# A change to a kernel

A Trainium2 kernel in raw Bass. Each change is traced through the code before it is run; then its result is given, and at the end why.

## The inputs

From the reference program:

~~~python
kernel_name = 'mk_metaformer_d4_conv_nhwc384_r4_c60a18'
~~~

The reference program's inputs, by name, type and shape:

~~~text
x: float32 [16, 16, 16, 96]
L0_conv_Wqkv: float32 [96, 288]
L0_conv_bqkv: float32 [288]
L0_conv_Wm: float32 [96, 96]
L0_conv_bm: float32 [96]
L0_conv_rel_table: float32 [49, 3]
L0_ffn_W1: float32 [384, 96]
L0_ffn_b1: float32 [384]
L0_ffn_W2: float32 [96, 384]
L0_ffn_b2: float32 [96]
L1_conv_w_qkv: float32 [96, 288]
L1_conv_w_out: float32 [96, 96]
L1_conv_b_out: float32 [96]
L1_ffn_gate_w: float32 [96, 4]
L1_ffn_gate_b: float32 [4]
L1_ffn_w1: float32 [4, 96, 384]
L1_ffn_b1: float32 [4, 384]
L1_ffn_w2: float32 [4, 384, 96]
L1_ffn_b2: float32 [4, 96]
L2_conv_w_pw1: float32 [96, 192]
L2_conv_star_scale: float32 [1]
L2_conv_star_bias: float32 [1]
L2_conv_w1: float32 [2, 8, 24, 24]
L2_conv_b1: float32 [2, 8, 24]
L2_conv_w2: float32 [2, 8, 24, 24]
L2_conv_b2: float32 [2, 8, 24]
L2_conv_w_pw2: float32 [192, 96]
L2_ffn_gate_w: float32 [96, 4]
L2_ffn_gate_b: float32 [4]
L2_ffn_w1: float32 [4, 96, 384]
L2_ffn_b1: float32 [4, 384]
L2_ffn_w2: float32 [4, 384, 96]
L2_ffn_b2: float32 [4, 96]
L3_conv_pwconv1_w: float32 [96, 192]
L3_conv_act1_scale: float32 [1]
L3_conv_act1_bias: float32 [1]
L3_conv_fc1_w: float32 [96, 24]
L3_conv_mlp_scale: float32 [1]
L3_conv_mlp_bias: float32 [1]
L3_conv_fc2_w: float32 [24, 768]
L3_conv_complex_weights: float32 [14, 8, 4, 2]
L3_conv_pwconv2_w: float32 [192, 96]
L3_ffn_gate_w: float32 [96, 4]
L3_ffn_gate_b: float32 [4]
L3_ffn_w1: float32 [4, 96, 384]
L3_ffn_b1: float32 [4, 384]
L3_ffn_w2: float32 [4, 384, 96]
L3_ffn_b2: float32 [4, 96]
~~~

## The kernel

This version passes the check below. Parts that the changes do not touch are left out, as marked.

~~~python
import numpy as np
import concourse.bass as bass
from concourse import mybir
from contextlib import ExitStack
F32 = mybir.dt.float32
F32R = mybir.dt.float32r
ALU = mybir.AluOpType
ACT = mybir.ActivationFunctionType
AX = mybir.AxisListType
P = 128
IMGS, HW, C = 16, 16, 96
TOK = IMGS * HW * HW
TILES = TOK // P
GT = 4
GROUPS = TILES // GT
GTOK = GT * P
HEADS, DH = 3, 32
QSCALE = DH ** -0.5
HID, EXP = 384, 4
CH = HID // P
CK = EXP * CH
# ... lines 22 to 24 left out
NF = 4
# ... lines 26 to 29 left out
FT = 6
# ... lines 31 to 35 left out
def program(nc, a, out):
    ctx = ExitStack()
    with ctx:
        def sb(name, shape, dt=F32):
            return ctx.enter_context(nc.sbuf_tensor(name, shape, dt))
        def sem(name):
            return ctx.enter_context(nc.semaphore(name))
        PS = ctx.enter_context(nc.psum_tensor("PS", [P, 8, 512], F32))
        def bank(i, n=512, rows=P):
            return PS[0:rows, i, 0:n]
        TB = bank(7, 512, C)
# ... lines 47 to 59 left out
        XH = [sb(f"XH{i}", [P, GTOK], F32R) for i in range(2)]
        XL = [sb(f"XL{i}", [P, GTOK], F32R) for i in range(2)]
        raw = sb("raw", [P, EXP * HID])
# ... lines 63 to 70 left out
        qT = sb("qT", [P, GTOK])
# ... lines 72 to 75 left out
        PT = sb("PT", [P, HEADS, GTOK])
        sm = sb("sm", [P, HEADS * GT])
        rc = sb("rc", [P, HEADS * GT])
        OT = sb("OT", [C + 1, GTOK])
# ... lines 80 to 85 left out
        gsum = sb("gsum", [P, 8])
        gsum2 = sb("gsum2", [P, 8])
        sg2 = sb("sg2", [P, CH * C])
        gmean = sb("gmean", [P, 16])
# ... lines 90 to 97 stand in the diff
        qe = sb("qe", [P, 2])
        qr = sb("qr", [P, 2])
        qs = sb("qs", [P, 2])
        ql = sb("ql", [P, 2, 2])
        Y2 = sb("Y2", [P, FT, C])
# ... lines 103 to 109 stand in the diff
        GB = PF[:].rearrange("p h t j -> p (h t j)")[:, 0:GT * EXP * C].rearrange("p (t e c) -> p t e c", t=GT, e=EXP)
        H = [sb(f"H{i}", [P, CK, GTOK]) for i in range(2)]
        tie = sb("tie", [P, 2, EXP, EXP])
        smx = sb("smx", [P, GT])
# ... lines 114 to 124 left out
        PWr = [sb(f"PWr{i}", [C, w]) for i, w in enumerate((2 * P, MED))]
        PWh = [sb(f"PWh{i}", [C, w], F32R) for i, w in enumerate((2 * P, MED))]
        PWl = [sb(f"PWl{i}", [C, w], F32R) for i, w in enumerate((2 * P, MED))]
        PO = [sb(f"PO{i}", [P, 2, C]) for i in range(2)]
        SBc = [sb(f"SBc{i}", [P, 2]) for i in range(2)]
        BL, BK, BR = 8, 24, 32
# ... lines 131 to 170 left out
        xin, x_first, watt, wffn, wmoe, wfft = (sem(n) for n in ("xin", "x_first", "watt", "wffn", "wmoe", "wfft"))
        ms_p, ms_v, ones_v, split_v = (sem(n) for n in ("ms_p", "ms_v", "ones_v", "split_v"))
        bias_pe, bias_v = sem("bias_pe"), sem("bias_v")
        wt_pe, wt_v, wm_s = sem("wt_pe"), sem("wt_v"), sem("wm_s")
        st_v, ag_p, xn_p = (sem(n) for n in ("st_v", "ag_p", "xn_p"))
        tp_pe, hi_a, lo_v, xt_used = (sem(n) for n in ("tp_pe", "hi_a", "lo_v", "xt_used"))
        xu = [sem(f"x_updated{i}") for i in range(8)]
        q_pe, k_pe, q_a, k_a, v_a, s_pe, sc_r, sc_a, mx_v, sub_v, exp_a = (
            sem(n) for n in ("q_pe", "k_pe", "q_a", "k_a", "v_a", "s_pe", "sc_r", "sc_a", "mx_v", "sub_v", "exp_a"))
        ptp_pe, pt_a, pt_v, tr_v, pv_pe, sum_v, rcp_v, nrm_v, ot_a, wo_pe = (
            sem(n) for n in ("ptp_pe", "pt_a", "pt_v", "tr_v", "pv_pe", "sum_v", "rcp_v", "nrm_v", "ot_a", "wo_pe"))
        ft_pe, fh_a, fl_v, fu_pe, y1_a, ab_v, gm1_v, gm2_v, g1_pe, g2_pe = (
            sem(n) for n in ("ft_pe", "fh_a", "fl_v", "fu_pe", "y1_a", "ab_v", "gm1_v", "gm2_v", "g1_pe", "g2_pe"))
        qs1_v, qs2_v = sem("qs1_v"), sem("qs2_v")
        fst_v, fag_p, fxn_p = (sem(n) for n in ("fst_v", "fag_p", "fxn_p"))
# ... lines 186 to 192 stand in the diff
        cw_pe, cw_a, w_pe, prod_v, y_p, pool_v, f1_pe, rt_a, rt_v, f2_pe, rt_pe, rt_x, le_a = (
            sem(n) for n in ("cw_pe", "cw_a", "w_pe", "prod_v", "y_p", "pool_v", "f1_pe", "rt_a", "rt_v", "f2_pe",
                             "rt_pe", "rt_x", "le_a"))
        cw_v, rt_h, sq_v = sem("cw_v"), sem("rt_h"), sem("sq_v")
        stored, rt_m, gb_p, pad_v = (sem(n) for n in ("stored", "rt_m", "gb_p", "pad_v"))
        block = ctx.enter_context(nc.Block())
        EW, MW = (4, 14, 18), 8
# ... lines 200 to 207 left out
        def walk(eng, body, first, lo, hi, last):
            for g in range(first, lo):
                body(g, g % 2)
            with eng.Fori(0, (hi + 1 - lo) // 2) as pair:
                body(2 * pair + lo, lo % 2)
                body(2 * pair + (lo + 1), 1 - lo % 2)
            for g in range(hi + 1, last + 1):
# ... lines 215 to 220 left out
        def attention_walk(eng, body):
            walk(eng, body, -2, 1, 4, GROUPS - 1)
        def moe_walk(eng, body):
            walk(eng, body, -1, 1, 4, GROUPS - 1)
        def mixer_walk(eng, body):
            walk(eng, body, -1, 1, 4, GROUPS - 1)
        PREPS = {0: 7, 2: 9, 3: 9, 4: 9, 5: 9, 6: 9, 7: 7}
        EPS = {0: EPS_C, 2: EPS_C, 3: EPS_T, 4: EPS_C, 5: EPS_T, 6: EPS_C, 7: EPS_T}
        def eps_of(phase, n):
            return EPS[phase + 1] if isinstance(n, int) and n >= GROUPS else EPS[phase]
        @block.sync
        def _(sp):
            with nc.allow_non_contiguous_dma(reason="small weights"):
                n = TILES // 4
                for i in range(4):
                    sp.dma_start(X[:, i * n * C:(i + 1) * n * C].rearrange("p (i c) -> p i c", c=C),
                                 a["x"][i * n * P:(i + 1) * n * P, :].rearrange("(i p) c -> p i c", p=P))\
                      .then_inc(xin if i else x_first, 16)
                sp.dma_start(w1raw[:], a["L0_ffn_W1"].rearrange("(c p) i -> p c i", p=P)).then_inc(wffn, 16)
# ... lines 240 to 255 stand in the diff
                        sp.dma_start(M2[x][:], a[nx + "_w2"].rearrange("e (c p) d -> p (e c) d", p=P)).then_inc(wmoe, 16)
                    sp.dma_start(tie[:], a["k_tie"]).then_inc(wfft, 16)
                    sp.dma_start(FDFT[:], a["k_dft"]).then_inc(wfft, 16)
                    sp.dma_start(GDFT[0:C], a["k_idft"]).then_inc(wfft, 16)
                    sp.dma_start(RB[:], a["k_bicubic"]).then_inc(wfft, 16)
                    sp.wait_ge(ms_p, 5)
                    for l, (w, nc_) in enumerate((("w_pw1", "L2_conv"), ("pwconv1_w", "L3_conv"))):
                        w2 = a["L2_conv_w_pw2" if l == 0 else "L3_conv_pwconv2_w"]
                        if l == 0:
                            sp.dma_start(PWr[l][:].rearrange("i (b k) -> i b k", b=BL)[:, :, 0:BK],
                                         a[f"{nc_}_{w}"].rearrange("i (b k) -> i b k", b=BL)).then_inc(wfft, 16)
                            for b in range(4):
                                sp.dma_start(PO[l][b * BR:b * BR + BK, :, :],
                                             w2.rearrange("(c b k) o -> b k c o", c=2, b=4)[b]).then_inc(wfft, 16)
                        else:
                            sp.dma_start(PWr[l][:], a[f"{nc_}_{w}"]).then_inc(wfft, 16)
                            sp.dma_start(PO[l][0:C], w2.rearrange("(k p) c -> p k c", p=C)).then_inc(wfft, 16)
                        sc, bi = ("star_scale", "star_bias") if l == 0 else ("act1_scale", "act1_bias")
                        sp.dma_start(SBc[l][:, 0:1], a[f"{nc_}_{sc}"].partition_broadcast(P)).then_inc(wfft, 16)
                        sp.dma_start(SBc[l][:, 1:2], a[f"{nc_}_{bi}"].partition_broadcast(P)).then_inc(wfft, 16)
                    for l in range(2):
                        w, b = a[f"L2_conv_w{l + 1}"], a[f"L2_conv_b{l + 1}"]
                        for k in range(2):
                            for r in range(2):
                                for o in range(2):
                                    rows, cols = (slice(64 * x + BR * k, 64 * x + BR * k + BK) for x in (r, o))
                                    sp.dma_start(BW[l][rows, :, cols],
                                                 w[int(r != o)].rearrange("(q k) i o -> k i q o", k=2)[k]).then_inc(wfft, 16)
                                sp.dma_start(BB[l][64 * r + BR * k:64 * r + BR * k + BK, :],
                                             b[r].rearrange("(q k) i -> k i q", k=2)[k]).then_inc(wfft, 16)
                    sp.dma_start(cwx[:], a["L3_conv_complex_weights"].rearrange("h w f r -> (h w) (f r)")).then_inc(wfft, 16)
                    sp.dma_start(fc1[:], a["L3_conv_fc1_w"]).then_inc(wfft, 16)
# ... lines 288 to 293 stand in the diff
                             X[:, g * GT * C:(g + 1) * GT * C].rearrange("p (i c) -> p i c", c=C)).then_inc(stored, 16)
            sp.wait_ge(stored, 16 * GROUPS)
        @block.gpsimd
        def _(pool):
# ... lines 298 to 301 left out
            def normalise(m, eps, n, have, part, x, xn, turned, done):
                def rows(v):
                    return v[:, 0:n].unsqueeze(2).to_broadcast([P, n, C])
                x = x.rearrange("p (t c) -> p t c", t=n)
                pool.wait_ge(have, m + 1)
                pool.tensor_tensor(msum[:, 0:n], stats[:, 0:n, 1], stats[:, 0:n, 4], ALU.add)
                pool.tensor_tensor(mdif[:, 0:n], stats[:, 0:n, 1], stats[:, 0:n, 4], ALU.subtract)
                pool.tensor_tensor(m2[:, 0:n], stats[:, 0:n, 2], stats[:, 0:n, 5], ALU.add).then_inc(part, 1)
# ... lines 310 to 312 left out
                pool.tensor_scalar(m2[:, 0:n], m2[:, 0:n], 1.0 / C, eps, ALU.mult, ALU.add).then_inc(part, 1)
# ... lines 314 to 316 left out
                pool.tensor_tensor(xn, x, rows(mean), ALU.subtract).then_inc(part, 1)
                pool.wait_ge(part, 6 * m + 3)
                pool.tensor_tensor(ve[:, 0:n], ve[:, 0:n], m2[:, 0:n], ALU.add).then_inc(part, 1)
# ... lines 320 to 322 left out
                pool.tensor_tensor(xn, xn, rows(rs), ALU.mult).then_inc(done, 1)
# ... lines 324 to 331 left out
            def moe(phase, k, e):
                def body(g, p):
                    if has(g, 0):
                        pool.wait_ge(gate_v, NGV * (8 * e + g) + 4)
# ... lines 336 to 339 left out
                    if has(g, 0):
                        b, n = 8 * e + g, 3 * (8 * e + g)
                        pool.wait_ge(gate_v, NGV * b + NGV)
                        pool.tensor_tensor(GB, G[:].unsqueeze(3).to_broadcast([P, GT, EXP, C]),
                                           B2[e][:].unsqueeze(1).to_broadcast([P, GT, EXP, C]), ALU.mult).then_inc(gb_p, 1)
                        pool.wait_ge(gb_p, n + 1)
                        pool.tensor_tensor(GB[:, :, 0:2, :], GB[:, :, 0:2, :], GB[:, :, 2:4, :], ALU.add).then_inc(gb_p, 1)
                        pool.wait_ge(gb_p, n + 2)
                        pool.tensor_tensor(GB[:, :, 0, :], GB[:, :, 0, :], GB[:, :, 1, :], ALU.add).then_inc(gb_p, 1)
# ... lines 349 to 351 left out
                        pool.tensor_tensor(x, x, GB[:, :, 0, :], ALU.add).then_inc(xu[phase], 1)
# ... lines 353 to 362 left out
            def mixer3(g, p):
                if has(g, 0):
                    for n, j in enumerate(BY_IMAGE):
                        pool.wait_ge(prod_v, 3 * (4 * g + n) + 3)
                        pool.wait_ge(pp_pe, 16 + 2 * g)
                        pool.tensor_tensor(OU[0:C, j // 2, j % 2, :], MA[:, j, :, :].rearrange("p r n -> p (r n)"),
                                           MB[:, j, :, :].rearrange("p r n -> p (r n)"), ALU.add).then_inc(y_p, 1)
# ... lines 370 to 381 left out
            pool.memset(PF[:], 0.0).then_inc(ms_p, 1)
            attention(0, 0)
            for q in range(FG):
                normalise(q, EPS_T, FT, fst_v, fag_p, X[:, q * FT * C:(q + 1) * FT * C], FX, ft_pe, fxn_p)
# ... lines 386 to 392 stand in the diff
            mixer_walk(pool, mixer3)
            moe(7, 6, 2)
        @block.scalar
        def _(act):
            with nc.allow_non_contiguous_dma(reason="small weights"):
                act.dma_start(ident[:], a["k_ident"]).then_inc(watt, 16)
                act.dma_start(raw[0:C, 0:3 * C], a["L0_conv_Wqkv"]).then_inc(watt, 16)
                act.wait_ge(ms_v, 1)
                act.dma_start(raw[C:C + 1, 0:3 * C], a["L0_conv_bqkv"].rearrange("(a n) -> a n", a=1)).then_inc(watt, 16)
# ... lines 402 to 405 left out
                act.dma_start(raw[0:C, 3 * C:6 * C], a["L1_conv_w_qkv"]).then_inc(watt, 16)
# ... lines 407 to 410 left out
            def prep_hi(m, p):
                act.wait_ge(tp_pe, m + 1)
                after(act, xt_used, m - 1)
                act.activation(XH[p][0:C, :], TB, ACT.Copy).then_inc(hi_a, 1)
# ... lines 415 to 418 left out
            def attention(phase, ka):
                bs = 32 if ka == 0 else 64
                def body(g, p):
# ... lines 422 to 424 left out
                    if has(g, 1) and ka == 1:
                        act.wait_ge(s_pe, n + 2)
                        after(act, nrm_v, n + 1)
                        rows = slice(0, bs)
                        S = PS[rows, 3:6, :].rearrange("p h (t j) -> p h t j", t=GT)[:, :, :, rows]
                        act.activation(SC[rows, :, :, 0:bs], S, ACT.Copy).then_inc(sc_a, 1)
                    if has(g, 0) and ka == 1:
                        after(act, pv_pe, n)
                        for h in range(2):
                            act.wait_ge(ptp_pe, 3 * g + h + 1)
                            act.activation(PT[:, h, :], bank(h), ACT.Copy).then_inc(pt_a, 1)
# ... lines 436 to 438 left out
                    if has(g, 0):
                        act.wait_ge(pv_pe, n + 1)
                        after(act, wo_pe, n)
                        act.activation(OT[0:C, :], bank(6, 512, C), ACT.Copy).then_inc(ot_a, 1)
                    if has(g, 2):
                        act.wait_ge(q_pe, n + 3)
                        after(act, s_pe, n + 2)
                        act.activation(qT[0:C, :], bank(0, 512, C), ACT.Copy, scale=QSCALE).then_inc(q_a, 1)
                        act.wait_ge(k_pe, n + 3)
                        for h in range(HEADS):
                            rows = slice(h * DH, (h + 1) * DH)
# ... lines 450 to 454 left out
                    if has(g, 1):
                        act.wait_ge(xt_used, m + 2)
                        act.activation(V[:].rearrange("p t c -> p (t c)"), bank(2, GT * C), ACT.Copy).then_inc(v_a, 1)
# ... lines 458 to 463 left out
            for q in range(-1, FG):
                if 0 <= q + 1 < FG:
                    for j in range(6):
# ... lines 467 to 469 left out
                        act.activation(Y1[(q + 1) % 2][:, c, u * 3 * P:(u + 1) * 3 * P], bank(j % 3, 3 * P), ACT.Identity,
                                       bias=b1c[:, c:c + 1]).then_inc(y1_a, 1)
                if q + 2 < FG:
                    ffn_hi(q + 2)
                if 0 <= q + 1 < FG:
                    for c in range(CH):
                        act.wait_ge(cl_v, 3 * (q + 1) + c + 1)
                        after(act, fd_pe, 2 * (q + 1))
                        act.activation(YH[:, c, :], Y1[(q + 1) % 2][:, c, :], ACT.Gelu, scale=qs[:, 0:1]).then_inc(ge_a, 1)
            prep_hi(8, 0)
            prep_hi(9, 1)
            attention(2, 1)
            def moe(phase, k, e):
                def gelus(b, p, lo, hi):
# ... lines 484 to 490 stand in the diff
                    if has(g, 2, 2, PREPS[phase]):
                        prep_hi(8 * k + g + 2, p)
                    if has(g, 1):
                        gelus(8 * e + g + 1, 1 - p, 9, 12)
                moe_walk(act, body)
            def mix_relu(kc, k, g):
# ... lines 497 to 499 left out
                for i in range(2):
                    if i == 1:
                        act.wait_ge(xt_used, 8 * k + g + 2)
                    ts = slice(2 * i, 2 * i + 2)
                    act.activation(R[kc][:, ts, :], bank(4 + i, 2 * WID[kc]).rearrange("p (t m) -> p t m", t=2), ACT.Relu)\
                       .then_inc(r_a, 1)
                    if kc == 1:
                        act.wait_ge(r_a, 2 * s + i + 1)
                        act.activation(R[kc][:, ts, :], R[kc][:, ts, :], ACT.Square).then_inc(sq_a, 1)
            def mix_spectrum(kc, g, p):
                s = 8 * kc + g + 1
                for n, j in enumerate(BY_IMAGE):
# ... lines 512 to 523 left out
                    else:
                        act.activation(XF[1 - p][:, c, :, i, :],
                                       bank(DB[kc][j], 2 * FR, C).rearrange("p (r f) -> p r f", r=2), ACT.Copy).then_inc(xf_a, 1)
            def mix_out(kc, g):
                s = 8 * kc + g
                for i in range(2):
                    act.wait_ge(pp_pe, 2 * s + i + 1)
                    after(act, id_pe, s)
                    act.activation(PSs[0:C, i, :], bank(PB[kc][i], 3 * C, C), ACT.Copy).then_inc(ps_a, 1)
# ... lines 533 to 570 left out
            for j in range(3):
                act.wait_ge(cw_pe, j + 1)
                act.activation(CW[:, j * FR:(j + 1) * FR], bank(j, FR, NF), ACT.Copy,
# ... lines 574 to 590 left out
                    routing_exp(g + 2)
                    routing_hi(g + 2, p)
            mixer_walk(act, mixer3)
            moe(7, 6, 2)
# ... lines 595 to 601 stand in the diff
                dve.wait_ge(split_v, count + 1)
                dve.tensor_tensor(lo, src, hi.bitcast(F32), ALU.subtract).then_inc(split_v, 1)
            def prep_stats(m, n, prev, this):
                if isinstance(n, int) and n >= GROUPS:
                    dve.wait_ge(this, n - GROUPS + 1)
                    n = n - GROUPS
# ... lines 608 to 615 left out
            def prep_lo(m, p, pool=None):
                dve.wait_ge(hi_a, m + 1)
                dve.tensor_tensor(XL[p][0:C, :], TB, XH[p][0:C, :].bitcast(F32), ALU.subtract).then_inc(lo_v, 1)
                if pool is not None:
                    after(dve, f1_pe, pool - 1)
                    dve.tensor_reduce(pl[:, p, :], TB.rearrange("p (i n) -> p i n", i=2), AX.X, ALU.add).then_inc(pool_v, 1)
# ... lines 622 to 637 left out
            def attention(phase, ka, prev):
# ... lines 639 to 641 left out
                def body(g, p):
# ... lines 643 to 646 left out
                    if has(g, 1) and ka == 0:
                        dve.wait_ge(s_pe, n + 2)
                        after(dve, tr_v, g + 1)
                        for q in range(P // bs):
                            rows = slice(q * bs, (q + 1) * bs)
# ... lines 652 to 655 left out
                    if has(g, 1) and ka == 1:
                        dve.wait_ge(s_pe, n + 2)
                        after(dve, nrm_v, n + 1)
                        rows = slice(bs, P)
# ... lines 660 to 673 left out
                    if has(g, 1):
# ... lines 675 to 679 left out
                        if ka == 1:
                            after(dve, ptp_pe, 3 * g + 3)
                            for q in range(P // bs):
                                rows = slice(q * bs, (q + 1) * bs)
# ... lines 684 to 687 left out
                        else:
# ... lines 689 to 692 left out
                            for q in range(P // bs):
                                rows = slice(q * bs, (q + 1) * bs)
# ... lines 695 to 702 left out
                    if has(g, 0):
                        dve.wait_ge(wo_pe, n + 1)
                        dve.tensor_tensor(xg(g), xg(g), bank(6, GT * C), ALU.add).then_inc(upd, 1)
# ... lines 706 to 720 left out
            for i in range(2):
                dve.memset(XH[i][C:P, :].bitcast(F32), 0.0)
                dve.memset(XL[i][C:P, :].bitcast(F32), 0.0)
# ... lines 724 to 727 left out
            for i in range(2):
                ins = dve.memset(XH[i][C:C + 1, :].bitcast(F32), 1.0)
            ins.then_inc(ones_v, 1)
            prep_stats(1, 1, (x_first, 16), None)
            dve.wait_ge(watt, 16 * 12)
# ... lines 733 to 740 stand in the diff
            bp = bank(0, 16 * HEADS).rearrange("p (j h) -> p h j", h=HEADS)
            for k in range(2):
                cols = slice(16 * k, 16 * k + 16)
                ins = dve.tensor_tensor(BI[:, :, cols], bp, bm0[:, cols].unsqueeze(1).to_broadcast([P, HEADS, 16]), ALU.mult)
            ins.then_inc(bias_v, 1)
            dve.wait_ge(bias_v, 1)
            dve.tensor_tensor(BI[:], BI[:], bm1[:].unsqueeze(1).to_broadcast([P, HEADS, 32]), ALU.add).then_inc(bias_v, 1)
# ... lines 748 to 750 left out
            dve.tensor_copy(w1t[:], bank(1, HID, C)).then_inc(wt_v, 1)
            dve.wait_ge(wt_pe, 2)
            dve.tensor_copy(w2t[:], bank(2, CH * C).rearrange("p (c o) -> p c o", c=CH)).then_inc(wt_v, 1)
            dve.wait_ge(wt_v, 2)
            dve.tensor_reduce(gsum[0:C, 0:FG], w1t[:, 0:FG * gs1].rearrange("p (g n) -> p g n", g=FG), AX.X, ALU.add)
            dve.tensor_reduce(gsum2[:, 0:FG], w2t[:, :, 0:FG * gs2].rearrange("p c (g n) -> p g c n", g=FG), AX.XY, ALU.add)\
# ... lines 757 to 760 left out
            dve.tensor_scalar(gmean[:, 0:FG], bank(3, FG), 1.0 / (gs1 * C), None, ALU.mult)
            dve.tensor_scalar(gmean[:, 8:8 + FG], bank(4, FG), 1.0 / (gs2 * HID), None, ALU.mult).then_inc(wt_v, 1)
            dve.wait_ge(wt_v, 5)
            s2 = sg2[:].rearrange("p (c o) -> p c o", c=CH)
            for g in range(FG):
                c1, c2 = slice(g * gs1, (g + 1) * gs1), slice(g * gs2, (g + 1) * gs2)
# ... lines 767 to 770 left out
            for g in range(FG):
                c1, c2 = slice(g * gs1, (g + 1) * gs1), slice(g * gs2, (g + 1) * gs2)
                dve.scalar_tensor_tensor(W1B[0:C, c1], w1t[:, c1], gmean[0:C, g:g + 1], sg[0:C, c1], ALU.is_gt, ALU.subtract)
                ins = dve.scalar_tensor_tensor(W2B[:, :, c2], w2t[:, :, c2], gmean[:, 8 + g:9 + g], s2[:, :, c2],
                                               ALU.is_gt, ALU.subtract)
# ... lines 776 to 785 stand in the diff
                    ins = dve.memset(b[C:P], 0.0)
                ins.then_inc(pad_v, 1)
            def mixer_weights():
                dve.memset(PO[1][C:P], 0.0)
# ... lines 790 to 794 left out
                for i in range(2):
                    halves(PWh[i][:], PWl[i][:], PWr[i][:], MW + 3 * i)
                    dve.tensor_scalar(BW[i][64:P, :, 0:64], BW[i][64:P, :, 0:64], -1.0, None, ALU.mult).then_inc(split_v, 1)
            dve.wait_ge(ms_p, 4)
            attention(0, 0, (xin, 16 * 3))
            dve.wait_ge(xu[0], GROUPS)
            dve.wait_ge(ms_p, 6)
            def second_scale(r):
                dve.wait_ge(g2_pe, 2 * r + 2)
                dve.tensor_scalar(qe[:, 1:2], PS[:, 7, 384:385], QEPS, None, ALU.add).then_inc(qs2_v, 1)
# ... lines 805 to 810 left out
            for q in range(-1, FG + 1):
                r, first, output = q - 1, 0 <= q + 1 < FG, 0 <= q < FG
                for j in range(6):
                    if 0 < q + 1 < FG:
                        first_max(q + 1, j)
                    if r >= 0 and j == 2:
                        dve.wait_ge(g2_pe, 2 * r + 1)
                        dve.tensor_reduce(gmx[:, 1:2], PS[0:1, 7, 256:256 + P], AX.X, ALU.max).then_inc(gm2_v, 1)
# ... lines 819 to 823 left out
                if r >= 0:
# ... lines 825 to 827 left out
                    dve.scalar_tensor_tensor(x6(r), Y2[:], qs[:, 1:2], x6(r), ALU.mult, ALU.add).then_inc(xu[1], 1)
                if q + 3 < FG:
                    ffn_stats(q + 3)
                if first:
                    dve.wait_ge(g1_pe, 2 * (q + 1) + 1)
                    dve.tensor_reduce(gmx[:, 0:1], PS[0:1, 7, 0:P], AX.X, ALU.max).then_inc(gm1_v, 1)
                    dve.wait_ge(g1_pe, 2 * (q + 1) + 2)
                    dve.tensor_scalar(qe[:, 0:1], PS[:, 7, P:P + 1], QEPS, None, ALU.add).then_inc(qs1_v, 1)
# ... lines 836 to 847 left out
                if output:
                    after(dve, xu[1], q)
                    for u in range(2):
                        dve.wait_ge(fd_pe, 2 * q + u + 1)
                        dve.tensor_tensor(Y2[:, 3 * u:3 * u + 3, :], bank(3 + u, 3 * C).rearrange("p (t c) -> p t c", t=3),
                                          b2bc[:].unsqueeze(1).to_broadcast([P, 3, C]), ALU.add).then_inc(y2_v, 1)
                    dve.wait_ge(y2_v, 3 * q + 2)
                    dve.tensor_reduce(am1[:, 1:2], Y2[:], AX.XY, ALU.max, apply_absolute_value=True).then_inc(gm2_v, 1)
                if FG - 2 <= q < FG:
                    dve.wait_ge(fxn_p, FG)
                    prep_stats(8 + q - (FG - 2), q - (FG - 2), (xu[1], 2), None)
# ... lines 859 to 867 stand in the diff
                dve.wait_ge(gate_v, NGV * b + 2)
                dve.tensor_reduce(smx[:], sc, AX.X, ALU.max).then_inc(gate_v, 1)
                dve.wait_ge(gate_v, NGV * b + 3)
                dve.tensor_tensor(dl[:], sc, smx[:].unsqueeze(2).to_broadcast([P, GT, EXP]), ALU.subtract).then_inc(gate_v, 1)
            def gating_tail(b):
                exr = ex[:].unsqueeze(3).to_broadcast([P, GT, EXP, EXP])
                exc = ex[:].unsqueeze(2).to_broadcast([P, GT, EXP, EXP])
# ... lines 875 to 877 left out
                dve.tensor_reduce(s0[:], ex[:], AX.X, ALU.add).then_inc(gate_v, 1)
                dve.wait_ge(gate_v, NGV * b + 5)
                dve.tensor_tensor(cg[:], cg[:], tie[:, 0, :, :].unsqueeze(1).to_broadcast([P, GT, EXP, EXP]), ALU.mult)
                dve.tensor_tensor(ce[:], ce[:], tie[:, 1, :, :].unsqueeze(1).to_broadcast([P, GT, EXP, EXP]), ALU.mult)\
                   .then_inc(gate_v, 1)
                dve.wait_ge(gate_v, NGV * b + 6)
                dve.tensor_tensor(cg[:], cg[:], ce[:], ALU.add).then_inc(gate_v, 1)
                dve.wait_ge(gate_v, NGV * b + 7)
                dve.tensor_reduce(rk[:], cg[:], AX.X, ALU.add).then_inc(gate_v, 1)
                dve.wait_ge(gate_v, NGV * b + 8)
                dve.scalar_tensor_tensor(me[:], rk[:], 2.0, ex[:], ALU.is_lt, ALU.mult).then_inc(gate_v, 1)
                dve.wait_ge(gate_v, NGV * b + 9)
                dve.tensor_reduce(s1[:], me[:], AX.X, ALU.add).then_inc(gate_v, 1)
                dve.wait_ge(gate_v, NGV * b + 10)
                dve.scalar_tensor_tensor(s1[:], s0[:], 1e-9, s1[:], ALU.mult, ALU.add).then_inc(gate_v, 1)
                dve.wait_ge(gate_v, NGV * b + 11)
                dve.reciprocal(s0[:], s1[:]).then_inc(gate_v, 1)
                dve.wait_ge(gate_v, NGV * b + 12)
                dve.tensor_tensor(G[:], me[:], s0[:].unsqueeze(2).to_broadcast([P, GT, EXP]), ALU.mult).then_inc(gate_v, 1)
                dve.wait_ge(gate_v, NGV * b + 13)
            def combine(b, g, t):
                dve.wait_ge(dn_pe, 4 * b + t + 1)
                for e in range(EXP):
                    if e > 0:
                        dve.wait_ge(part_v, 3 * (4 * b + t) + e)
                    ins = dve.scalar_tensor_tensor(xt(g, t), bank(4 + t % 2)[:, e * C:(e + 1) * C], G[:, t, e:e + 1],
                                                   xt(g, t), ALU.mult, ALU.add)
                    if e < EXP - 1:
                        ins.then_inc(part_v, 1)
                ins.then_inc(comb_v, 1)
            def moe(phase, k, e, pool_next=False):
                def body(g, p):
# ... lines 910 to 916 stand in the diff
                        gating_tail(b)
                    if has(g, 0):
                        for t in range(2):
                            combine(b, g, t)
                    if prep:
                        prep_lo(m + 2, p, g + 2 - GROUPS if pool_next and isinstance(g, int) and g + 2 >= GROUPS else None)
# ... lines 923 to 927 left out
            def mix_h(kc, g):
                s = 8 * kc + g + 1
                after(dve, dft_pe, 4 * s)
                for i in range(2):
                    ts = slice(2 * i, 2 * i + 2)
                    if kc == 0:
                        dve.wait_ge(r_a, 2 * s + i + 1)
                        dve.tensor_tensor(R[kc][:, ts, :], R[kc][:, ts, :], R[kc][:, ts, :], ALU.mult).then_inc(sq_v, 1)
# ... lines 936 to 940 left out
            def mix_x(kc, g, upd):
                dve.wait_ge(id_pe, 8 * kc + g + 1)
                dve.tensor_tensor(xg(g), xg(g), bank(IB[kc], GT * C), ALU.add).then_inc(upd, 1)
# ... lines 944 to 972 left out
            def routing(i):
# ... lines 974 to 976 left out
                L = TB[:, 16:16 + 4 * NF].rearrange("p (f c i) -> p f c i", f=NF, c=2)
# ... lines 978 to 1035 left out
        def _(pe):
            def three(o, wh, wl, xh, xl):
                pe.matmul(o, wh, xh, start=True, stop=False)
                pe.matmul(o, wh, xl, start=False, stop=False)
                return pe.matmul(o, wl, xh, start=False, stop=True)
# ... lines 1041 to 1070 left out
            def attention(phase, ka):
                wh, wl = WAh[ka], WAl[ka]
                def body(g, p):
# ... lines 1074 to 1081 left out
                    if more:
                        pe.wait_ge(q_a, n + 2)
                        pe.wait_ge(k_a, n + 2)
                        for t in range(GT):
                            for h in range(HEADS):
                                ts = slice(t * P, (t + 1) * P)
# ... lines 1088 to 1097 left out
                    if has(g, 0):
# ... lines 1099 to 1105 left out
                        for t in range(GT):
                            for h in range(HEADS):
                                rows = slice(h * DH, (h + 1) * DH)
# ... lines 1109 to 1120 left out
                    if more:
                        xh, xl = XH[1 - p], XL[1 - p]
                        for t in range(GT):
                            ts = slice(t * P, (t + 1) * P)
# ... lines 1125 to 1158 left out
            pe.wait_ge(xu[0], GROUPS)
# ... lines 1160 to 1165 left out
            def second_max(r):
                pe.wait_ge(gm2_v, 2 * r + 1)
                pe.wait_ge(qs1_v, 3 * min(r + 1, FG - 1) + 1)
                pe.transpose(PS[0:1, 7, 256:256 + P], am1[:, 1:2], ident[:]).then_inc(g2_pe, 1)
            def second_scale(r):
                pe.wait_ge(gm2_v, 2 * r + 2)
                pe.matmul(PS[:, 7, 384:385], onesf[0:1, :], gmx[:, 1:2], start=True, stop=True).then_inc(g2_pe, 1)
            for q in range(-1, FG + 1):
# ... lines 1174 to 1183 left out
                if 0 <= q + 1 < FG:
                    pe.wait_ge(gm1_v, 2 * (q + 1) + 1)
                    after(pe, qs2_v, 3 * (q - 1) + 1)
                    pe.transpose(PS[0:1, 7, 0:P], am1[:, 0:1], ident[:]).then_inc(g1_pe, 1)
# ... lines 1188 to 1191 left out
                if 0 <= q + 1 < FG:
                    pe.wait_ge(gm1_v, 2 * (q + 1) + 2)
                    pe.matmul(PS[:, 7, P:P + 1], onesf[0:1, :], gmx[:, 0:1], start=True, stop=True).then_inc(g1_pe, 1)
# ... lines 1195 to 1201 left out
            def moe(phase, k, e, busy):
                def up(b, p, lo, hi):
                    for c in range(lo, hi):
# ... lines 1205 to 1218 stand in the diff
                    if t == 0:
                        pe.wait_ge(gelu_a, CK * b + CK)
                    after(pe, comb_v, 4 * b + t - 1)
                    for x in range(EXP):
                        for c in range(CH):
                            j = x * CH + c
                            for rows in (slice(0, P // 2), slice(P // 2, P)):
                                ins = pe.matmul(Y[rows, x * C:(x + 1) * C], H[p][:, j, t * P + rows.start:t * P + rows.stop],
                                                M2[e][:, j, :], start=c == 0, stop=c == CH - 1)
                    ins.then_inc(dn_pe, 1)
                def body(g, p):
# ... lines 1230 to 1235 stand in the diff
                        if has(g, 0):
                            down(b, g, p, t)
                        if t == 1 and has(g, 2, 2, PREPS[phase]):
                            prep_turn(m + 2)
                    if has(g, 1):
# ... lines 1241 to 1246 stand in the diff
            def mix_h(kc, k, g, p):
                m = 8 * k + g
                pe.wait_ge(lo_v, m + 2)
                for t in range(GT):
                    ts = slice(t * P, (t + 1) * P)
                    ins = three(PS[:, 4 + t // 2, (t % 2) * WID[kc]:(t % 2 + 1) * WID[kc]], XH[1 - p][0:C, ts], XL[1 - p][0:C, ts],
# ... lines 1253 to 1423 left out
~~~

## The check

Each version is built for the chip and then run in the instruction-level simulator with its race detector on. The run must end, and the outputs must be finite and agree with the reference within bounds. A version can fail by a data race, a semaphore race, a deadlock, NaN or inf, wrong values, a read of memory that it has not written, or a refusal by the build. The simulator fills memory that was never written with NaN and refuses most reads of bytes that still belong to an earlier tile.

## Change 1, to the kernel above

~~~diff
--- before.py
+++ after.py
@@ -90,8 +90,8 @@
         sg = sb("sg", [P, HID])
         b1c = sb("b1c", [P, CH])
         b2bc = sb("b2bc", [P, C])
-        FH = sb("FH", [P, FT * P], F32R)
-        FL = sb("FL", [P, FT * P], F32R)
+        FHL = sb("FHL", [P, 2 * FT * P], F32R)
+        FH, FL = FHL[:, 0:FT * P], FHL[:, FT * P:2 * FT * P]
         am = sb("am", [P, 2, 6])
         am1 = sb("am1", [P, 2])
         gmx = sb("gmx", [1, 2])
@@ -103,7 +103,11 @@
         M1h = [sb(f"M1h{i}", [P, EXP * HID], F32R) for i in range(3)]
         M1l = [sb(f"M1l{i}", [P, EXP * HID], F32R) for i in range(3)]
         M2 = [sb(f"M2_{i}", [P, CK, C]) for i in range(3)]
+        B1 = [sb(f"B1_{i}", [P, CK]) for i in range(3)]
+        X4 = sb("X4", [P, GTOK], F32R)
+        XS = [[XH[0][:], FHL[:, 0:GTOK], FHL[:, GTOK:2 * GTOK]], [XH[1][:], FHL[:, 2 * GTOK:3 * GTOK], X4[:]]]
         GWr = [sb(f"GWr{i}", [P, EXP]) for i in range(3)]
+        GBr = [sb(f"GBr{i}", [P, 2 * EXP]) for i in range(3)]
         GW = [sb(f"GW{i}", [P, 2 * EXP], F32R) for i in range(3)]
         gs = sb("gs", [P, GT, 2 * EXP])
         B2 = [sb(f"B2_{i}", [P, EXP, C]) for i in range(3)]
@@ -186,7 +190,7 @@
         cl_v, ge_a, fd_pe, y2_v = (sem(n) for n in ("cl_v", "ge_a", "fd_pe", "y2_v"))
         up_pe, gelu_a, dn_pe, gate_v, gexp_p, comb_v = (
             sem(n) for n in ("up_pe", "gelu_a", "dn_pe", "gate_v", "gexp_p", "comb_v"))
-        part_v = sem("part_v")
+        part_v, low_d, row_d = sem("part_v"), sem("low_d"), sem("row_d")
         h_pe, r_a, sq_a, h_v, dft_pe, xf_a, m1_pe, o1_a, m2_pe, z_a = (
             sem(n) for n in ("h_pe", "r_a", "sq_a", "h_v", "dft_pe", "xf_a", "m1_pe", "o1_a", "m2_pe", "z_a"))
         c_v, zx_p, o_v, pp_pe, ps_a, id_pe = (sem(n) for n in ("c_v", "zx_p", "o_v", "pp_pe", "ps_a", "id_pe"))
@@ -240,16 +244,32 @@
                 sp.dma_start(w2raw[:], a["L0_ffn_W2"]).then_inc(wffn, 16)
                 sp.dma_start(b1c[:], a["L0_ffn_b1"].rearrange("(c p) -> p c", p=P)).then_inc(wffn, 16)
                 sp.dma_start(b2bc[:], a["L0_ffn_b2"].partition_broadcast(P)).then_inc(wffn, 16)
-                for i, nm in enumerate(("L1_ffn", "L2_ffn", "L3_ffn")):
+                def expert_rows(i):
                     sp.wait_ge(split_v, (4, EW[0] + 2, EW[1] + 2)[i])
                     sp.dma_start(raw[0:C, :].rearrange("c (e h) -> c e h", e=EXP),
-                                 a[nm + "_w1"].rearrange("e c h -> c e h")).then_inc(wm_s, 16)
-                    sp.dma_start(raw[C:C + 1, :], a[nm + "_b1"].rearrange("(a e) h -> a (e h)", a=1)).then_inc(wm_s, 16)
-                    if i > 0:
-                        continue
+                                 a[f"L{i + 1}_ffn_w1"].rearrange("e c h -> c e h")).then_inc(wm_s, 16)
+                def low_rows(i):
+                    sp.wait_ge(split_v, EW[i] + 2)
+                    for r in range(3):
+                        j, k = (x for x in range(3) if x != r)
+                        for x, m in ((j, M1h[i]), (k, M1l[i])):
+                            o = m[C:P].rearrange("p (t r n) -> p t r n", r=3, n=P)[:, :, r, :]
+                            w = M1h[i][x * 32:x * 32 + 32].rearrange("p (t r n) -> p t r n", r=3, n=P)[:, :, r, :]
+                            sp.dma_start(o.bitcast(F32), w.bitcast(F32)).then_inc(row_d, 16)
+                def stack(e, g):
+                    p = g % 2
+                    sp.wait_ge(lo_v, 8 * (2 + 2 * e) + g + 1)
+                    for j in range(3):
+                        if j > 0:
+                            sp.dma_start(XS[p][j][0:C].bitcast(F32), XH[p][0:C, :].bitcast(F32)).then_inc(low_d, 16)
+                        sp.dma_start(XS[p][j][C:P].bitcast(F32), XL[p][j * 32:j * 32 + 32, :].bitcast(F32)).then_inc(low_d, 16)
+                expert_rows(0)
+                for _ in range(1):
                     for x, nx in enumerate(("L1_ffn", "L2_ffn", "L3_ffn")):
                         sp.dma_start(GWr[x][0:C, :], a[nx + "_gate_w"]).then_inc(wmoe, 16)
-                        sp.dma_start(GWr[x][C:C + 1, :], a[nx + "_gate_b"].rearrange("(a n) -> a n", a=1)).then_inc(wmoe, 16)
+                        sp.dma_start(GBr[x][:, 0:EXP], a[nx + "_gate_b"].partition_broadcast(P)).then_inc(wmoe, 16)
+                        sp.dma_start(B1[x][:].rearrange("p (e c) -> p e c", e=EXP),
+                                     a[nx + "_b1"].rearrange("e (c p) -> p e c", p=P)).then_inc(wmoe, 16)
                         sp.dma_start(B2[x][:].rearrange("p e d -> p (e d)"),
                                      a[nx + "_b2"].rearrange("e d -> (e d)").partition_broadcast(P))\
                             .then_inc(wmoe, 16)
@@ -288,6 +308,18 @@
                     sp.dma_start(fc2[:], a["L3_conv_fc2_w"]).then_inc(wfft, 16)
                     sp.dma_start(msb[:, 0:1], a["L3_conv_mlp_scale"].partition_broadcast(24)).then_inc(wfft, 16)
                     sp.dma_start(msb[:, 1:2], a["L3_conv_mlp_bias"].partition_broadcast(24)).then_inc(wfft, 16)
+                low_rows(0)
+                expert_rows(1)
+                for g in range(2):
+                    stack(0, g)
+                low_rows(1)
+                expert_rows(2)
+                for g in range(2, GROUPS):
+                    stack(0, g)
+                low_rows(2)
+                for e in range(1, 3):
+                    for g in range(GROUPS):
+                        stack(e, g)
             for g in range(GROUPS):
                 sp.wait_ge(xu[7], g + 1)
                 sp.dma_start(out[g * GTOK:(g + 1) * GTOK, :].rearrange("(i p) c -> p i c", p=P),
@@ -386,7 +418,7 @@
             prep(2, 1, 0)
             prep(2, 1, 1)
             attention(2, 1)
-            pool.wait_ge(wmoe, 16 * 12)
+            pool.wait_ge(wmoe, 16 * 15)
             moe(3, 2, 0)
             mixer_walk(pool, mixer2)
             moe(5, 4, 1)
@@ -484,7 +516,7 @@
                     for c in range(lo, hi):
                         act.wait_ge(up_pe, CK * b + c + 1)
                         after(act, dn_pe, 4 * b - 4)
-                        act.activation(H[p][:, c, :], bank(c % 4), ACT.Gelu).then_inc(gelu_a, 1)
+                        act.activation(H[p][:, c, :], bank(c % 4), ACT.Gelu, bias=B1[e][:, c:c + 1]).then_inc(gelu_a, 1)
                 def body(g, p):
                     if has(g, 1):
                         gelus(8 * e + g + 1, 1 - p, 0, 9)
@@ -595,7 +627,7 @@
         @block.vector
         def _(dve):
             for i in range(3):
-                dve.memset(GWr[i][C:P, :], 0.0)
+                dve.memset(GBr[i][:, EXP:], 0.0)
             dve.memset(raw[C:P, :], 0.0).then_inc(ms_v, 1)
             def halves(hi, lo, src, count):
                 dve.tensor_copy(hi, src).then_inc(split_v, 1)
@@ -733,8 +765,8 @@
             for w in range(2):
                 halves(WAh[w][:], WAl[w][:], raw[:, w * 3 * C:(w + 1) * 3 * C], 2 * w)
             prep_lo(0, 0)
-            dve.memset(FH[C:P, :].bitcast(F32), 0.0)
-            dve.memset(FL[C:P, :].bitcast(F32), 0.0)
+            dve.memset(FH[C:P].bitcast(F32), 0.0)
+            dve.memset(FL[C:P].bitcast(F32), 0.0)
             dve.memset(kT, 0.0).then_inc(ms_v, 1)
             prep_lo(1, 1)
             dve.wait_ge(bias_pe, 1)
@@ -776,10 +808,10 @@
             ins.then_inc(wt_v, 1)
             def expert_weights(i):
                 if i == 0:
-                    dve.wait_ge(wmoe, 16 * 12)
-                dve.wait_ge(wm_s, 32 * (i + 1))
-                halves(M1h[i][:], M1l[i][:], raw[:], EW[i])
-                halves(GW[i][:, 0:EXP], GW[i][:, EXP:], GWr[i][:], EW[i] + 2)
+                    dve.wait_ge(wmoe, 16 * 15)
+                dve.wait_ge(wm_s, 16 * (i + 1))
+                halves(M1h[i][0:C], M1l[i][0:C], raw[0:C], EW[i])
+                halves(GW[i][0:C, 0:EXP], GW[i][0:C, EXP:], GWr[i][0:C], EW[i] + 2)
             def zero_rows(e, buffers):
                 dve.wait_ge(dn_pe, 4 * GROUPS * (e + 1))
                 for b in buffers:
@@ -859,9 +891,10 @@
             for i in range(2):
                 prep_lo(8 + i, i)
             attention(2, 1, (xu[1], FG))
-            def gating_head(b, m):
+            def gating_head(b, m, b_layer):
                 dve.wait_ge(xt_used, m + 1)
-                dve.tensor_copy(gs[:].rearrange("p t e -> p (t e)"), bank(6, GT * 2 * EXP)).then_inc(gate_v, 1)
+                dve.tensor_tensor(gs[:], bank(6, GT * 2 * EXP).rearrange("p (t e) -> p t e", t=GT),
+                                  GBr[b_layer][:].unsqueeze(1).to_broadcast([P, GT, 2 * EXP]), ALU.add).then_inc(gate_v, 1)
                 dve.wait_ge(gate_v, NGV * b + 1)
                 sc = gs[:, :, 0:EXP]
                 dve.tensor_tensor(sc, sc, gs[:, :, EXP:], ALU.add).then_inc(gate_v, 1)
@@ -910,7 +943,7 @@
                     b, m = 8 * e + g, 8 * k + g
                     prep = has(g, 2, 2, PREPS[phase])
                     if has(g, 0):
-                        gating_head(b, m)
+                        gating_head(b, m, e)
                     if prep:
                         prep_stats(m + 2, g + 2, xu[phase - 1], xu[phase])
                     if has(g, 0):
@@ -1205,14 +1238,19 @@
                         if isinstance(b, int) and b == 8 * e and c == busy:
                             pe.wait_ge(xu[phase - 1], GROUPS)
                         after(pe, gelu_a, CK * b + c - 3)
+                        j, k = (x for x in range(3) if x != c % 3)
                         cs = slice(c * P, (c + 1) * P)
-                        three(bank(c % 4), M1h[e][:, cs], M1l[e][:, cs], XH[p][:], XL[p][:]).then_inc(up_pe, 1)
+                        pe.matmul(bank(c % 4), M1h[e][:, cs], XS[p][j], start=True, stop=False)
+                        pe.matmul(bank(c % 4), M1l[e][:, cs], XS[p][k], start=False, stop=False)
+                    for c in range(lo, hi):
+                        rows, cs = slice(c % 3 * 32, c % 3 * 32 + 32), slice(c * P, (c + 1) * P)
+                        pe.matmul(bank(c % 4), M1h[e][rows, cs], XL[p][rows, :], start=False, stop=True).then_inc(up_pe, 1)
                 def gate(b, p):
                     after(pe, gate_v, NGV * b - NGV + 1)
                     for t in range(GT):
                         ts, o = slice(t * P, (t + 1) * P), 2 * t * EXP
-                        pe.matmul(PS[:, 6, o:o + 2 * EXP], XH[p][:, ts], GW[e][:], start=True, stop=False)
-                        ins = pe.matmul(PS[:, 6, o:o + EXP], XL[p][:, ts], GW[e][:, 0:EXP], start=False, stop=True)
+                        pe.matmul(PS[:, 6, o:o + 2 * EXP], XH[p][0:C, ts], GW[e][0:C], start=True, stop=False)
+                        ins = pe.matmul(PS[:, 6, o:o + EXP], XL[p][0:C, ts], GW[e][0:C, 0:EXP], start=False, stop=True)
                     ins.then_inc(xt_used, 1)
                 def down(b, g, p, t):
                     Y = bank(4 + t % 2, EXP * C)
@@ -1230,6 +1268,7 @@
                     b, m = 8 * e + g, 8 * k + g
                     if has(g, 1):
                         pe.wait_ge(lo_v, m + 2)
+                        pe.wait_ge(low_d, 80 * (b + 2))
                     for t in range(GT):
                         if has(g, 1):
                             up(b + 1, 1 - p, 3 * t, 3 * t + 3)
@@ -1241,6 +1280,7 @@
                         if isinstance(g, int) and g == -1:
                             pe.wait_ge(xu[phase - 1], GROUPS)
                         gate(b + 1, 1 - p)
+                pe.wait_ge(row_d, 96 * (e + 1))
                 moe_walk(pe, body)
             pe.wait_ge(split_v, 8)
             moe(3, 2, 0, 6)
~~~

### Trace

1. Hunks in order.
 - FH and FL become halves of one FHL, [P, 1536].
 - B1, X4, XS and GBr are new; XS is built on XH, on three 512-column slices of FHL, and on X4.
 - Semaphores low_d and row_d are new.
 - SP: `expert_rows`, `low_rows`, `stack`; the b1 row DMA becomes B1 loads and the gate bias goes to GBr.
 - SP tail: low_rows and stacks interleaved.
 - Pool and DVE wmoe thresholds go from 12 to 15 times 16; wm_s goes from 32 to 16 per layer.
 - ACT: Gelu takes `bias=B1[e][:, c:c + 1]`.
 - DVE: GBr memset, FH/FL memset indexing, halves limited to rows 0:C, gating_head adds GBr.
 - PE: `up` becomes two full matmuls plus one of 32 rows; gate uses 0:C; waits on low_d and row_d are added.

2. Does the packed arithmetic equal the old three products? For c%3 = r, j and k are the other two indices. M1h[C:P] in the r columns holds Wh rows of block j, and M1l[C:P] holds Wh rows of block k. XS[p][j][C:P] is XL block j. So matmul one gives Wh·Xh + Wh_j·Xl_j, matmul two gives Wl·Xh + Wh_k·Xl_k, and the third gives Wh_r·Xl_r. The sum is Wh·Xh + Wl·Xh + Wh·Xl. Width 1536 = 4·3·128, so `(t r n)` with t=4 matches c = 3t+r. The values agree. Bias moves to Gelu: B1 holds `"e (c p) -> p e c"`, flat index e·3+c, the same as the matmul's chunk.

3. PSUM order in `up`: for lo=0, chunks 0, 1, 2 open banks 0, 1, 2, then close in a second loop. Each is a different bank, so no group's start clears another's bits. For lo=3, bank 3 is free, and banks 0 and 1 need gelu_a through chunks 0 and 1: `after(pe, gelu_a, CK*b + c - 3)` gives 1 and 2 at c=4, 5. Those chunks had up_pe increments in the previous call, so no cycle arises. The 32-row operands start at partitions 0, 32 and 64 on both sides, and consecutive ones go to different banks.

4. wmoe count: five DMAs per layer (GWr, GBr, B1, B2, M2) times 3 is 15; `16 * 15` matches. wm_s has one DMA per expert_rows and the wait is 16·(i+1). expert_rows(1) follows split_v ≥ 6, which halves(M1h[0]) reaches only after its wm_s wait, so that wait has no competing increment.

5. New reads. B1 on ACT follows up_pe, which follows PE's `split_v, 8`, reached by DVE after wmoe 240. GBr columns 4..7 come from the DVE memset at the top, 0..3 from DMA under wmoe. GW rows C:P are no longer written, and gate reads only `GW[e][0:C]`. XS rows: XH[p] and the FHL/X4 slices get 0:C and C:P from stack's five DMAs. FHL at 3·512 = 1536 columns fits exactly.

6. Do stack's writes collide with old readers of the same buffers? stack(e,g) waits `lo_v, 8 * (2 + 2 * e) + g + 1`. prep_lo waits hi_a, and prep_hi does `after(act, xt_used, m - 1)`, so group m-2's gate has finished. The gate follows all twelve ups of that group in PE order, and the Trainium skill's TensorE page says matmuls complete in program order. The previous reads of that parity are over. Refilling XH and XL at m+2 needs gate m, which follows PE's low_d wait, so DMA reads are covered too, provided that wait really means what it counts.

7. What does the low_d wait mean? A stack is 5 DMAs of 16, hence 80. In body g PE does `pe.wait_ge(low_d, 80 * (b + 2))`: at g=-1, e=0 that is 80, meant as "stack 0 landed". Could stack 1's increments supply part of it? SP runs
 `for g in range(2): stack(0, g)`
with only a lo_v wait between: 17, then 18. No SP wait on low_d exists, so stack 1 can be issued with stack 0's DMAs in flight.

8. Is lo_v ≥ 18 held back until PE has passed its wait for 80? In the steady state it would be: prep_turn(m+2) stands in body g at `t == 1`, after that body's low_d wait, so tp_pe, hi_a, lo_v and then stack(g+2) come after PE's wait for stack g+1. For g=0, stack 2 is behind the wait for 160; a middle trip g=3 puts stack 5 behind the wait for stack 4; the last, stack 7, is behind the wait for stack 6. Those are ordered.

9. The first pair is different. In MoE, `has(g, 2, 2, PREPS[phase])` starts at group 2, so groups 0 and 1 (m = 16, 17) are prepared in the phase before; PREPS[2] = 9 says attention prepares two beyond its eight. The attention lines for that are left out, but moe's printed bodies prepare nothing below group 2, and moe's ups at g=-1 come later on PE. So both lo_v values 17 and 18 can be up before PE reaches its wait for 80. Stack 0 and stack 1 are then ten DMAs on one semaphore, with a wait for half the total. The same recurs at e=1 and e=2: the wait for 80·9, say, with stacks of groups 0 and 1 prepared in the mixer phase.

10. The Trainium skill's DMA page states this case: with two DMAs in flight on one semaphore, a wait for the earlier one's count can pass because the later one's engine completions fill it, and completion is not FIFO per issuing engine. Issue order on SP does not close it. The kernel itself separates `x_first` from `xin` for its own early wait. If the wait passes early, `up` reads XS[0] slices still being written.

11. row_d has a similar shape: PE waits 96 while low_rows(1) adds another 96 on the same semaphore. low_rows(1) needs split_v ≥ 16; where DVE calls expert_weights(1) is left out, so this one stays open. For the same reason, whether SP's wait for 16 before stack(0, 2) could block PE cannot be settled here.

12. Space: X4 adds 2 KiB and B1 and GBr a few hundred bytes per partition; the total cannot be formed.

13. Ranking: the first low_d wait can be met by increments of two different stacks, with nothing ordering the second stack's issue after it. That is structural and occurs at the first trip of moe(3). Its consequence, PE reading XS under DMA writes, is the same fault as data. An open deadlock or row_d question ranks below. The forecast is a semaphore race.

Verdict before the run: it fails with a semaphore race (chance of passing: 17 in 100).

### Result

The version failed with a semaphore race.

~~~text
SemaphoreRace: PE (I-9324) waits for semaphore $177 low_d >= 80, which can be met by SP (I-132) (incremented it to 16), SP (I-133) (incremented it to 32), SP (I-134) (incremented it to 48), SP (I-135) (incremented it to 64), SP (I-136) (incremented it to 80) and also by SP (I-138) (incremented it to 96), SP (I-139) (incremented it to 112), SP (I-140) (incremented it to 128), SP (I-141) (incremented it to 144), SP (I-142) (incremented it to 160): on hardware the wait may pass after either.
~~~

## Trying a fix

Step 9 found it: PE's `low_d >= 80` counts stack 0 (I-132 to I-136), and stack 1 (I-138 to I-142) can supply it too. A repair must order each stack after its predecessor's landing; `row_d` in `low_rows` gets the same wait.

~~~diff
--- before.py
+++ after.py
@@ -250,4 +250,6 @@
                                  a[f"L{i + 1}_ffn_w1"].rearrange("e c h -> c e h")).then_inc(wm_s, 16)
                 def low_rows(i):
+                    if i > 0:
+                        sp.wait_ge(row_d, 96 * i)
                     sp.wait_ge(split_v, EW[i] + 2)
                     for r in range(3):
@@ -259,4 +261,6 @@
                 def stack(e, g):
                     p = g % 2
+                    if 8 * e + g > 0:
+                        sp.wait_ge(low_d, 80 * (8 * e + g))
                     sp.wait_ge(lo_v, 8 * (2 + 2 * e) + g + 1)
                     for j in range(3):
~~~

Stack n is issued only after `low_d` holds all 80n counts of its predecessors, so every later increment follows those that PE's wait counts. `row_d` gains the same order at 96 per layer. The new waits need only DMAs already issued, so they add no cycle. The remaining risk is the older one: `low_rows(1)` stands before stack 2 and rests on a left-out call of `expert_weights(1)`, which could block or expose another race. Chance of passing: 76 in 100.

The patched version passed the check.

The pass confirms that waiting for all earlier stacks before issuing the next one removes the `low_d` race; the patched version was not run on a chip. This cures the fault and keeps the packed matmuls. It gives up the overlap of stacks 0 and 1, although they fill different buffers. The try's sentence that a repair must order each stack after its predecessor's landing is too strict: a separate semaphore for each of the two parities would also keep stack 1's increments out of the wait for stack 0. The `row_d` wait was not tested alone, so the run does not show that it was needed. The left-out call of `expert_weights(1)` caused no deadlock.

## Why change 1 failed

The rule is that of a wait for at least a count: an increment that it did not count is safe when ordered after the wait or after the increments that it counted, and stack 1's increments were ordered after neither. Before the change `up` read `XH[p]` and `XL[p]` directly and `lo_v` guarded them, so no DMA completion was involved.

A chip could be harmed: PE could read `XS[0]` slices that have not fully landed (not run).

The trace in hindsight. The forecast was right. Steps 7 to 9 decided it: no SP wait on `low_d`, and `lo_v` 17 and 18 both reachable before PE's wait for 80. One detail of step 5 is false, without bearing on the verdict: `stack` writes only rows C:P of `XH[p]`, since it copies 0:C only for j > 0, and rows 0:C of `XH[p]` come from ACT's `prep_hi`. Step 9 leaned on unseen attention lines and on `PREPS[2]` = 9; the message supports it for the first pair. Its claim that the fault recurs for e = 1 and 2 was not run. Of the doubts in step 11, the patched version keeps `low_rows(1)` ahead of `stack(0, 2)` and does not deadlock. It also orders `low_rows(1)` after the first 96 counts, so the doubt about `row_d` in the failing version stays open.

To carry over. When a change adds DMAs that refill alternating buffers on one completion semaphore, check whether a refill can be issued before the consumer's wait for the refill before it and also before that earlier refill has landed; if so, the count for the earlier one can be filled by the later one. The first two refills of each phase are the place to look first, since nothing in that phase's loop holds the second one back.
